# A change to a kernel

A Trainium2 kernel in raw Bass. Each change is traced through the code before it is run; then its result is given, and at the end why.

## The inputs

From the reference program:

~~~python
kernel_name = 'mk_macaron_d1_jaxref_r8_19df3a'
~~~

The reference program's inputs, by name, type and shape:

~~~text
L0_attn_x: float32 [2, 1024, 256]
L0_attn_Wq: float32 [256, 256]
L0_attn_Wk: float32 [256, 256]
L0_attn_Wv: float32 [256, 256]
L0_attn_Wo: float32 [256, 256]
L0_attn_Wg1: float32 [256, 16]
L0_attn_Wg2: float32 [16, 256]
L0_attn_norm_weight: float32 [256]
L0_ffn_gate_weight: float32 [32, 256]
L0_ffn_w1: float32 [32, 128, 256]
L0_ffn_w2: float32 [32, 256, 128]
L0_ffn_w3: float32 [32, 128, 256]
L0_ffn_sw1: float32 [256, 256]
L0_ffn_sw2: float32 [256, 256]
L0_ffn_sw3: float32 [256, 256]
~~~

## The kernel

This version passes the check below. Parts that the changes do not touch are left out, as marked.

~~~python
import itertools
import numpy as np
import concourse.bass as bass
from concourse import mybir
from contextlib import ExitStack
F32 = mybir.dt.float32
F16 = mybir.dt.float16
I32 = mybir.dt.int32
ALU = mybir.AluOpType
ACT = mybir.ActivationFunctionType
AX = mybir.AxisListType
P = 128
# ... lines 13 to 16 left out
E, I = 32, 128
NG, TOPG, TOPK = 8, 3, 6
# ... lines 19 to 23 left out
ST = (T * TOPK + E * (P - 1)) // P
ST += ST % 2
NQ = ST // 2
NB = T * TOPK // P
NP = NB // 2
# ... lines 29 to 33 left out
RX = 8
# ... lines 35 to 39 left out
RY = 2
RA = 2 * RY
# ... lines 42 to 44 left out
TB, KS = 512, SI // P
# ... lines 46 to 49 left out
NOW, LATE = (0, 2), (1, 3)
# ... lines 51 to 60 left out
def begun(value):
    return not isinstance(value, int) or value > 0
def last_of(value, most):
    return min(value, most) if isinstance(value, int) else value
def hold(eng, sem, value, held):
    eng.wait_ge(sem, value)
    eng.sem_inc(held, 1)
class Chain:
# ... lines 69 to 74 left out
    def loop(self, turns, steps, body, start=0):
        before = self.n
        with self.eng.Fori(start, start + turns) as it:
            self.n, self.k = it * steps + (before - start * steps), 0
            body(it)
            assert self.k == steps, (self.k, steps)
        self.n = before + turns * steps
def program(nc, x_in, w13_in, w2_in, gate_in, sw13_in, sw2_in, wqkv_in, wg1_in, wg2_in, wo_in, nw_in,
            const_in, turn_in, out, table, y_table, columns_table):
    ctx = ExitStack()
    with ctx:
# ... lines 86 to 101 left out
        s_rows, s_yst = [sem(f"s_rows{u}") for u in range(RX)], [sem(f"s_yst{u}") for u in range(RY)]
        e_xp, e_in, e_xt, e_h, e_s, e_g, e_gp, e_gt, e_yp, e_y = (
# ... lines 104 to 152 left out
        def moe(f, combine, share, ring, area, sw13, sw2):
            with ExitStack() as mem:
# ... lines 155 to 163 left out
                rows = [back[:, u * 2 * H:(u + 1) * 2 * H] for u in range(RX)]
# ... lines 165 to 190 left out
                low, first_token, lap = sb("low", [P, NG - TOPG]), sb("first_token", [P, 1]), sb("lap", [P, 2])
# ... lines 192 to 217 left out
                done, read = f * NQ, f * NP
# ... lines 219 to 226 left out
                with nc.Block() as block:
                    @block.sync
                    def _(sp):
# ... lines 230 to 248 left out
                        def store(it, u):
                            m = it * RY + u
                            sp.wait_ge(e_y, done + m * 2 + 2)
                            sp.dma_start(y_table.rearrange("(p t) h -> p t h", t=ST)[:, bass.ds(m * 4, 4), :],
                                         y[u].rearrange("p (t h) -> p t h", h=H)).then_inc(s_yst[u], 16)
                            if f == 1 or u > 0:
                                sp.wait_ge(s_yst[(u - 1) % RY], (it + f * (NQ // 2 // RY) + (u > 0)) * 16)
                            else:
                                sp.wait_ge(s_yst[(u - 1) % RY], it * 16)
                            sp.sem_inc(s_there, 4)
                        turns = NQ // 2 // RY - (f == 0)
                        if f == 0:
                            with sp.Fori(0, FILLS) as it:
                                sp.dma_start(
                                    y_table.rearrange("(p t) h -> p t h", t=ST)[:, bass.ds(it * FILL + ST - FILLS * FILL, FILL), :],
                                    w13[:, 0:FILL * H].rearrange("p (t h) -> p t h", h=H)).then_inc(s_fill, 16)
                                for u in range(RY):
                                    store(it, u)
                            sp.wait_ge(s_fill, FILLS * 16)
                        with sp.Fori(0 if f else FILLS, turns) as it:
                            for u in range(RY):
                                store(it, u)
                        if f == 0:
                            sp.wait_ge(e_h, NQ - EDGE)
# ... lines 273 to 276 left out
                        for u in range(RY):
                            sp.wait_ge(s_yst[u], (f + 1) * (NQ // 2 // RY) * 16)
                        sp.sem_inc(s_there, 4)
                        if f == 1:
                            sp.wait_ge(e_h, done + NQ)
# ... lines 282 to 290 left out
                    def _(pool):
# ... lines 292 to 313 left out
                        for q in range(NP):
                            if f == 0 and AHEAD <= q < EDGE + RX + AHEAD:
                                pool.wait_ge(e_xp, q - AHEAD - max(0, q - EDGE - AHEAD) // EDGE + 1)
                            elif AHEAD <= q < EDGE + AHEAD:
                                pool.wait_ge(e_xp, read + q - AHEAD + 1)
                            elif q >= RX:
                                pool.wait_ge(e_xp, read + q - RX + 1)
                            for a in range(2):
                                t = 2 * q + a
                                pool.indirect_dma_start(
                                    out=rows[q % RX][:, a * H:(a + 1) * H], out_offset=None, in_=table,
                                    in_offset=bass.IndirectOffsetOnAxis(ap=slots[:, t:t + 1], axis=0)
                                ).then_inc(s_rows[q % RX], 16)
                        def stored(k):
                            end = pool.value_load(last_of_column[k:k + 1, 0:1], min_val=1, max_val=ST)
                            hold(pool, s_there, end + 4, s_held)
                        pool.wait_ge(s_known, 2)
                        pool.wait_ge(e_xp, read + NP)
                        for n in range(columns):
                            k = TOPK - 1 - n
                            stored(k)
                            for i in range(NT):
                                g = n * NT + i
                                if g >= len(returned):
                                    pool.wait_ge(s_add, g - len(returned) + 1)
                                if f == 0 and g % 2 == 0:
                                    pool.wait_ge(e_h, NQ - NT - 3 + g // 2)
                                pool.indirect_dma_start(
                                    out=returned[g % len(returned)], out_offset=None, in_=y_table,
                                    in_offset=bass.IndirectOffsetOnAxis(
                                        ap=combine[:, i * TOPK + k:i * TOPK + k + 1], axis=0)
                                ).then_inc(s_back[n] if n < TOPK - 1 else s_last[i // 4], 16)
                    @block.scalar
                    def _(act):
                        if f == 0:
                            act.wait_ge(s_half, 1)
                            nc.scalar.activation(start[:, 0:1], half[:, 0:1], ACT.Silu)
                        act.wait_ge(s_c, 32)
                        nc.scalar.mul(first_token[:, :], c("token", 0, 1), float(P))
                        nc.scalar.copy(before16[:, :], c("before"))
                        nc.scalar.copy(v3(iota6, TOPK), wide(c("iota"), TOPK)).then_inc(s_six, 1)
                        for i in range(NT):
                            act.wait_ge(s_tr, i + 1)
                            nc.scalar.copy(xnT[:, :].rearrange("p (c t) -> p c t", c=KC)[:, :, i * P:(i + 1) * P],
                                           bT[i % 2][:, 0:H].rearrange("p (c t) -> p c t", c=KC)).then_inc(s_xt, 1)
                        def silu(it):
                            act.wait_ge(s_h, it + 1)
                            if it:
                                act.wait_ge(s_g, it)
                            for k in range(KS):
                                last = nc.scalar.activation(s1[:, k * TB:(k + 1) * TB], bS[k][:, :], ACT.Silu)
                            last.then_inc(s_si, 1)
                        def exponentials():
                            act.wait_ge(s_d, 1)
                            nc.scalar.activation(wts[:, :], equal[:, :], ACT.Exp).then_inc(s_e, 1)
                        def numbered(i):
                            act.wait_ge(s_oh, i + 1)
                            nc.scalar.activation(oh[i % RO], oh[i % RO], ACT.Copy, scale=c("number", i, i + 1)).then_inc(s_ohs, 1)
                        if f == 0:
                            silu(0)
                        exponentials()
                        for i in range(NT):
                            numbered(i)
                            if f == 0 and i == 2:
                                silu(1)
                        def gate(q, u):
                            act.wait_ge(e_h, done + q + 1)
                            if begun(q - 1):
                                act.wait_ge(e_g, done + q - 1)
                            nc.scalar.activation(two(es[u % 2][:, :]), part(u, 0), ACT.Silu).then_inc(e_s, 1)
                        def output(q, u, lap):
                            act.wait_ge(e_yp, done + q + 1)
                            stored = (f * (NQ // RA) + lap) * 16
                            if u % 2 == 0 and begun(stored):
                                act.wait_ge(s_yst[u // 2], stored)
                            nc.scalar.copy(y[u // 2][:, u % 2 * 2 * H:(u % 2 + 1) * 2 * H], bY[u % 2][:, :]).then_inc(e_y, 1)
                        def columns_of(t, n):
                            _, values = nc.values_load_multi_w_load_instructions(
                                which[0:1, bass.ds(t + ST, n)], engines=[mybir.EngineType.Activation], min_val=0,
# ... lines 393 to 399 stand in the diff
                                last = nc.scalar.copy(xt[u % 2][:, a * H:(a + 1) * H].rearrange("p (k i) -> p k i", k=KC),
                                                      blocks[:, :, bass.ds(column[a], P)])
                            last.then_inc(e_xt, 1)
                        def pairs(q0, lap, n=RA, first=False, more=True):
                            column = columns_of(q0 * 2 + 2, 2 * n if more else 2 * n - 2)
                            for i in range(n):
                                if i < n - 1 or more:
                                    tile_columns(q0 + i + 1, i + 1, column[2 * i:2 * i + 2])
                                gate(q0 + i, i)
                                if i > 1 or not first:
                                    output(q0 + i - 2, (i - 2) % RA, lap - (i < 2))
# ... lines 411 to 421 stand in the diff
                            for it in range(T // TB):
                                silu(it)
                    @block.vector
                    def _(dve):
                        def stats(i):
                            if f == 0 and i % 4 == 0:
                                dve.wait_ge(s_x[i // 4], 16)
                            ch(nc.vector.bn_stats(st[:, 6 * i:6 * i + 6], x[:, i * H:(i + 1) * H]))
                            dve.sem_inc(s_held, 1)
                            nc.vector.bn_aggr(mv[:, 2 * i:2 * i + 2], st[:, 6 * i:6 * i + 6]).then_inc(s_var, 1)
                        def norm(i):
                            if i % 2 == 0:
                                dve.wait_ge(s_rstd, i // 2 + 1)
                            nc.vector.tensor_scalar(xn[:, i * H:(i + 1) * H], x[:, i * H:(i + 1) * H],
                                                    mv[:, 2 * i:2 * i + 1], rs[:, i:i + 1],
                                                    ALU.subtract, ALU.mult).then_inc(s_xn, 1)
                        stats(0)
                        stats(1)
                        for i in range(0, NT, 2):
                            if i + 2 < NT:
                                stats(i + 2)
                                stats(i + 3)
                            norm(i)
                            norm(i + 1)
                        lg = bL[:, 0:E16]
                        def found(out, val, n, pad, k):
                            for i in range(NT):
                                last = nc.vector.max(top[:, 8 * i:8 * i + 8], val[:, pad * i:pad * i + n])
                            ch(last)
                            ch(nc.vector.tensor_copy(v3(top[:, :], 8)[:, :, k:8],
                                                     low[:, 0:8 - k].unsqueeze(1).broadcast_to([P, NT, 8 - k])))
                            for i in range(NT):
                                last = nc.vector.match_replace(out[:, pad * i:pad * (i + 1)], top[:, 8 * i:8 * i + 8],
                                                               val[:, pad * i:pad * (i + 1)], 3e38)
                            ch(last)
                        def by_group(ap):
                            return ap.rearrange("p (t g e) -> p t g e", g=NG, e=EG)
                        dve.wait_ge(s_lg, NT)
                        dve.wait_ge(s_low, 1)
                        ch(nc.vector.tensor_reduce(v3(group, PADG)[:, :, 0:NG], by_group(lg), AX.X, ALU.max))
                        found(group_out, group, NG, PADG, TOPG)
                        ch(nc.vector.tensor_scalar(group_out, group_out, -3e38, None, ALU.add))
                        ch(nc.vector.tensor_tensor(
                            v3(val, PADE)[:, :, 0:E].rearrange("p t (g e) -> p t g e", e=EG), by_group(lg),
                            v3(group_out, PADG)[:, :, 0:NG].unsqueeze(3).broadcast_to([P, NT, NG, EG]), ALU.add))
                        found(val_out, val, E, PADE, TOPK)
                        nc.vector.tensor_scalar(v3(msk16[:, :], E), v3(val_out, PADE)[:, :, 0:E], 3e38, None, ALU.is_equal
                                                ).then_inc(s_chosen, 1)
                        ch(nc.vector.tensor_reduce(red[:, :], v3(lg, E), AX.X, ALU.max))
                        nc.vector.tensor_tensor(v3(equal[:, :], E), v3(lg, E), wide(red[:, :], E), ALU.subtract
                                                ).then_inc(s_d, 1)
                        def product(it):
                            dve.wait_ge(s_si, it + 1)
                            if it > 1:
                                dve.wait_ge(s_y, (it - 1) * 2)
                            for k in range(KS):
                                last = nc.vector.tensor_tensor(gTs[it % 2][:, k * TB:(k + 1) * TB], s1[:, k * TB:(k + 1) * TB],
                                                               bS[KS + k][:, :], ALU.mult)
                            last.then_inc(s_g, 1)
                        dve.wait_ge(s_tot, 1)
                        ch(nc.vector.tensor_copy(count[:, :], bIdx[:, 0:E]))
                        ch(nc.vector.tensor_scalar(inti[:, 0:E], count[:, :], float(P - 1), None, ALU.add))
                        ch(nc.vector.tensor_scalar(inti[:, 0:E], inti[:, 0:E], -P, None, ALU.bitwise_and))
                        ch(nc.vector.tensor_tensor_scan(first_row[:, :], ones[:, 0:E], count[:, :], 0.0, ALU.mult, ALU.add))
                        ch(nc.vector.scalar_tensor_tensor(first_row[:, :], first_row[:, :], 1.0, count[:, :], ALU.add, ALU.subtract))
# ... lines 487 to 529 left out
                        for n in range(1, NB // RR + 1):
                            ch(nc.vector.tensor_scalar(lap[:, n - 1:n], tile_start, float(n * RR * P), float(RR * P),
                                                       ALU.is_ge, ALU.mult))
                        for n in range(1, NB // RR + 1):
                            ch(nc.vector.tensor_tensor(tile_start, tile_start, lap[:, n - 1:n], ALU.subtract))
# ... lines 535 to 555 left out
                        def add_shared(v):
                            first = its[v // 2] * (TB // P) + v % 2 * 2
                            at = slice(first * H, (first + 2) * H)
                            dve.wait_ge(s_y, v + 1)
                            nc.vector.scalar_tensor_tensor(x[:, at], bYs[v % len(bYs)][:, :], 0.5, x[:, at], ALU.mult, ALU.add
                                                           ).then_inc(s_yc, 1)
                        if f == 0:
                            for v in range(2 * len(its)):
                                add_shared(v)
                        def copy_in(q, u, at):
                            dve.wait_ge(e_xp, read + q + 1)
                            if begun(q - 1):
                                dve.wait_ge(e_xt, done + q - 1)
                            new = bX[u % 2][:, :].rearrange("p (a k i) -> p k a i", a=2, k=KC)
                            last = nc.vector.tensor_copy(
                                blocks[:, :, bass.ds(at, 2 * P)].rearrange("p k (a i) -> p k a i", a=2), new)
                            if isinstance(q, int) and q and q % (RR // 2) == 0:
                                last = nc.vector.tensor_copy(blocks[:, :, RR * P:SPAN], new[:, :, 0])
                            last.then_inc(e_in, 1)
                        def multiply(q, u):
                            dve.wait_ge(e_s, done + q + 1)
                            if begun(q - 1):
                                dve.wait_ge(e_gp, done + q - 1)
                            nc.vector.tensor_tensor(two(eg[u % 2][:, :]), two(es[u % 2][:, :]), part(u, 1), ALU.mult
                                                    ).then_inc(e_g, 1)
                        def copy_mid(q, u):
                            dve.wait_ge(e_gp, done + q + 1)
                            if begun(q - 1):
                                dve.wait_ge(e_yp, done + q - 1)
                            nc.vector.tensor_copy(egT[u % 2][:, :], bG[u % 2][:, 0:2 * P]).then_inc(e_gt, 1)
                        def weights():
                            dve.wait_ge(s_e, 1)
                            ch(nc.vector.tensor_reduce(red2[:, :], v3(wts[:, :], E), AX.X, ALU.add))
                            ch(nc.vector.tensor_tensor(wts[:, :], wts[:, :], msk16[:, :], ALU.mult))
                            ch(nc.vector.tensor_reduce(red[:, :], v3(wts[:, :], E), AX.X, ALU.add))
                            ch(nc.vector.scalar_tensor_tensor(red[:, :], red2[:, :], 1e-20, red[:, :], ALU.mult, ALU.add))
                            ch(nc.vector.reciprocal(red[:, :], red[:, :]))
                            ch(nc.vector.tensor_scalar(red[:, :], red[:, :], 0.5, None, ALU.mult))
                            ch(nc.vector.tensor_tensor(v3(wts[:, :], E), v3(wts[:, :], E), wide(red[:, :], E), ALU.mult))
                        def shares(k):
                            ch(nc.vector.tensor_tensor(v3(equal[:, :], E), v3(place[:, :], E),
                                                       v3(top[:, :], 8)[:, :, k:k + 1].broadcast_to([P, NT, E]), ALU.is_equal))
                            ch(nc.vector.tensor_tensor(equal[:, :], equal[:, :], wts[:, :], ALU.mult))
                            ch(nc.vector.tensor_reduce(v3(share[:, :], TOPK)[:, :, k], v3(equal[:, :], E), AX.X, ALU.add))
                        def add_row(n, i):
                            k, g = TOPK - 1 - n, n * NT + i
                            if n < TOPK - 1:
                                dve.wait_ge(s_back[n], NT * 16)
                            else:
                                dve.wait_ge(s_last[i // 4], NT // 4 * 16)
                            if n:
                                dve.wait_ge(s_add, g - NT + 1)
                            if f == 0:
                                dve.wait_ge(s_yc, 2 * len(its))
                            elif n > 3:
                                dve.wait_ge(s_yc, 2 if n == 4 else 4 if i < NT // 2 else 8)
                            nc.vector.scalar_tensor_tensor(
                                x[:, i * H:(i + 1) * H], returned[g % len(returned)], share[:, i * TOPK + k:i * TOPK + k + 1],
                                x[:, i * H:(i + 1) * H], ALU.mult, ALU.add).then_inc(s_add, 1)
                        def pairs(q0, n, at=None, first=False, final=False):
                            for i in range(n):
                                q = q0 + i
                                if first and i == 1:
                                    weights()
                                if first and 2 <= i < 2 + TOPK:
                                    shares(i - 2)
                                if at is not None:
# ... lines 623 to 628 stand in the diff
                                if final:
                                    for g in range(i * 2 * NT // n, (i + 1) * 2 * NT // n):
                                        add_row(g // NT, g % NT)
                        for q in range(2):
                            copy_in(q, q, q * 2 * P)
                        pairs(0, EDGE, first=True)
                        at, laps = EDGE, [n * RR // 2 - 2 for n in range(1, NB // RR + 1)] + [NP - 2]
                        for end_of in laps:
                            with dve.Fori(0, (end_of - at) // 2) as it:
                                pairs(it * 2 + at, 2, at=it * 4 * P + (at + 2) % (RR // 2) * 2 * P)
                            pairs(end_of, 2)
                            at = end_of + 2
                        with dve.Fori(0, (NQ - EDGE - NP) // 2) as it:
                            pairs(it * 2 + NP, 2)
                        pairs(NQ - EDGE, EDGE, final=True)
                        copy_mid(NQ - 1, NQ - 1)
                        if f == 1:
                            def add_rows(n, a=0, b=NT):
                                for i in range(a, b):
                                    add_row(n, i)
                            def shared_of(a, b):
                                for v in range(a, b):
                                    add_shared(v)
                            add_rows(2)
                            product(0)
                            add_rows(3)
                            product(1)
                            dve.wait_ge(s_add, 4 * NT)
                            shared_of(0, 2)
                            add_rows(4)
                            product(2)
                            dve.wait_ge(s_add, 5 * NT)
                            shared_of(2, 4)
                            product(3)
                            add_rows(5, 0, NT // 2)
                            shared_of(4, 8)
                            add_rows(5, NT // 2, NT)
                    @block.tensor
                    def _(pe):
                        def transpose_tile(i):
                            pe.wait_ge(s_xn, i + 1)
                            if i > 1:
                                pe.wait_ge(s_xt, i - 1)
                            for k in range(KC):
                                last = nc.tensor.transpose(bT[i % 2][:, k * P:(k + 1) * P],
                                                           xn[:, i * H + k * P:i * H + (k + 1) * P], ident)
                            last.then_inc(s_tr, 1)
                        def logits(i):
                            pe.wait_ge(s_xt, i + 1)
                            for k in range(KC):
                                last = nc.tensor.matmul(bL[:, i * E:(i + 1) * E], xnT[:, k * T + i * P:k * T + (i + 1) * P],
                                                        gate[:, k * E:(k + 1) * E],
                                                        start=(k == 0), stop=(k == KC - 1))
                            last.then_inc(s_lg, 1)
                        def shared_in(it, tokens):
                            if it == 0:
                                pe.wait_ge(s_shared, (f + 1) * 32)
                            else:
                                pe.wait_ge(s_g, it)
                            for m in range(2 * KS):
                                for k in range(KC):
                                    last = nc.tensor.matmul(
                                        bS[m][:, :], sw13[:, k * 2 * SI + m * P:k * 2 * SI + (m + 1) * P],
                                        tokens[:, k * T + its[it] * TB:k * T + (its[it] + 1) * TB],
                                        start=(k == 0), stop=(k == KC - 1))
                            last.then_inc(s_h, 1)
                        def results(v):
                            pe.wait_ge(s_g, v // 2 + 1)
                            if v >= len(bYs):
                                pe.wait_ge(s_yc, v - len(bYs) + 1)
                            for i in (2 * v % 4, 2 * v % 4 + 1):
                                for k in range(KS):
                                    last = nc.tensor.matmul(bYs[v % len(bYs)][:, i % 2 * H:(i % 2 + 1) * H],
                                                            gTs[v // 2 % 2][:, k * TB + i * P:k * TB + (i + 1) * P],
                                                            sw2[:, k * H:(k + 1) * H],
                                                            start=(k == 0), stop=(k == KS - 1))
                            last.then_inc(s_y, 1)
                        def ranks():
                            pe.wait_ge(s_chosen, 1)
                            pe.wait_ge(s_low, 1)
                            pe.wait_ge(s_six, 1)
                            for j in range(NT):
                                last = nc.tensor.matmul(bIdx[:, 0:E], ones16[:, :], msk16[:, j * E:(j + 1) * E],
                                                        start=(j == 0), stop=(j == NT - 1))
                            last.then_inc(s_tot, 1)
                            nc.tensor.matmul(bPos[:, 0:E16], before16[:, :], msk16[:, :],
                                             start=True, stop=False, skip_group_check=True)
                            for j in range(NT - 1):
                                cols = msk16[:, j * E:(j + 1) * E]
                                last = nc.tensor.matmul(v3(bPos[:, (j + 1) * E:E16], E), ones16[:, :],
                                                        cols.unsqueeze(1).broadcast_to([P, NT - 1 - j, E]),
                                                        start=False, stop=(j == NT - 2), skip_group_check=True)
                            last.then_inc(s_pos, 1)
                        def tokens_of_slots(i):
                            pe.wait_ge(s_ohh, i + 1)
                            pe.wait_ge(s_ohs, i + 1)
                            for k in range(TOPK):
                                last = nc.tensor.matmul(
                                    bIdx[:, 0:NB], v3(oh[i % RO], TOPK)[:, :, k], v3(ohh[i % RO], TOPK)[:, 0:NB, k],
                                    start=(i == 0 and k == 0), stop=(i == NT - 1 and k == TOPK - 1))
                            last.then_inc(s_idx, 1)
                        pe.wait_ge(s_c, 32)
                        for i in range(NT + 1):
                            if i < NT:
                                transpose_tile(i)
                            if i:
                                logits(i - 1)
                        if f == 0:
                            shared_in(0, xnT)
                        ranks()
                        if f == 0:
                            shared_in(1, xnT)
                        for i in range(NT):
                            tokens_of_slots(i)
                            if f == 0 and i in (8, 13):
                                results(i // 5 - 1)
                        pe.wait_ge(s_own, 1)
                        nc.tensor.matmul(bPos[:, 0:2 * ST], ones[:, 0:P], own[:, 0:2 * ST], start=True, stop=True).then_inc(s_which, 1)
                        pe.wait_ge(s_slots, 1)
                        pe.wait_ge(s_own, 2)
                        nc.tensor.transpose(bIdx[:, 0:P], most[:, :], ident).then_inc(s_which, 1)
                        if f == 0:
                            results(2)
                            results(3)
                            pe.wait_ge(s_yc, 2)
                        def experts_of(t, n):
                            _, values = nc.values_load_multi_w_load_instructions(
                                which[0:1, bass.ds(t, n)], engines=[mybir.EngineType.PE], min_val=0, max_val=E - 1,
                                skip_runtime_bounds_check_because="at most the last expert")
                            return list(values)
# ... lines 759 to 765 stand in the diff
                                                               rows[u][:, a * H + k * P:a * H + (k + 1) * P], ident)
                            last.then_inc(e_xp, 1)
                        def up(q, u, expert):
                            pe.wait_ge(e_xt, done + q + 1)
                            if begun(q - 1):
                                pe.wait_ge(e_g, done + q - 1)
                            for a in range(2):
                                for k in range(KC):
                                    last = nc.tensor.matmul(
                                        bH[u % 2][:, a * 2 * I:(a + 1) * 2 * I],
                                        xt[u % 2][:, a * H + k * P:a * H + (k + 1) * P],
                                        w13[:, bass.ds(expert[a] * WE + k * 2 * I, 2 * I)],
                                        start=(k == 0), stop=(k == KC - 1))
                            last.then_inc(e_h, 1)
                        def transpose_mid(q, u):
                            pe.wait_ge(e_g, done + q + 1)
                            if begun(q - 1):
                                pe.wait_ge(e_gt, done + q - 1)
                            for a in range(2):
                                last = nc.tensor.transpose(bG[u % 2][:, a * P:(a + 1) * P], eg[u % 2][:, a * I:(a + 1) * I], ident)
                            last.then_inc(e_gp, 1)
                        def down(q, u, expert):
                            pe.wait_ge(e_gt, done + q + 1)
                            if begun(q - 1):
                                pe.wait_ge(e_y, done + q - 1)
                            for a in range(2):
# ... lines 792 to 800 stand in the diff
                                if i % 4 == 0:
                                    known.update((2 * i + a, v) for a, v in enumerate(experts_of(q * 2, 8)))
                                if first and i == 1:
                                    pe.wait_ge(s_known, 2)
                                up(q, i, [known[2 * i], known[2 * i + 1]])
                                if i or not first:
                                    transpose_mid(q - 1, i + 1)
                                if first and i == 2 and f == 0:
                                    pe.wait_ge(s_yc, 2 * len(its))
                                if i > 1 or not first:
                                    down(q - 2, i, [known[2 * i - 4], known[2 * i - 3]])
                            return known
                        pe.wait_ge(s_known, 1)
                        transpose_in(0, 0, 0)
                        transpose_in(1, 1, 0)
                        if f == 0:
                            pe.wait_ge(s_big, N_BIG * 16)
                        pairs(0, 0, first=True)
# ... lines 819 to 829 stand in the diff
                            late_products(area, sw13, 0, 0).then_inc(s_h, 1)
                        if f == 1:
                            pe.wait_ge(s_again, 16)
                            shared_in(0, again)
                            pe.wait_ge(e_y, done + NQ)
                            for it in range(1, T // TB):
                                shared_in(it, again)
                                results(2 * it - 2)
                                results(2 * it - 1)
                            results(6)
                            results(7)
                return s_there, (s_h, s_si, s_g, s_y, s_yc)
        def attention(share, back, back_ok, gather_rows, all_there, shared, area, sw13, sw2, staged, ring):
            with ExitStack() as mem:
                def sb(name, shape, dt=F32):
                    return mem.enter_context(nc.sbuf_tensor(f"{name}_a", shape, dt))
                def pair(name, width, rows=P):
                    return [sb(f"{name}{b}", [rows, width]) for b in range(B)]
                def sem(name):
                    return ctx.enter_context(nc.semaphore(f"a_{name}"))
                st, mv, shift = pair("st", 6), pair("mv", 2), pair("shift", 1)
                power, root = pair("power", HEADS + 1), pair("root", HEADS + 1)
                free = RB * REST * H
                xn, xt = [[ring[:, free + k * H:free + (k + 1) * H] for k in (n, n + 1)] for n in (0, 2)]
                assert free + 4 * H <= (NB % RR + 1) * P
                wg = sb("wgate", [P, KC * H])
                turn, own = [sb("turn", [P, 4 * H]), sw13], sb("own", [P, OWN_W])
                qk, swap, rot = sb("qk", [P, 2 * H]), sb("swap", [P, 2 * H]), pair("rot", 2 * H)
                qT, kx = pair("qT", H), [[staged[:, (2 * q + b) * H:(2 * q + b + 1) * H] for b in range(B)] for q in range(2)]
                score, vz = [area[:, b * HEADS * P:(b + 1) * HEADS * P] for b in range(B)], pair("vz", HEADS * SLOT)
                sg, u, state = (pair(n, H) for n in ("sg", "u", "state"))
                sq, spread = sw2[:, 0:H], sw2[:, H:2 * H]
                late_s1 = area[:, KC * len(LATE) * TB:KC * (len(LATE) + 1) * TB]
                late_gT = [area[:, KC * (len(LATE) + 1) * TB:KC * (len(LATE) + 2) * TB], staged]
                wqkv, wo, nw = sb("wqkv", [P, KC * QKV]), sb("wo", [P, KC * H]), sb("nw", [P, KC])
                wg1, wg2 = sb("wg1", [HEADS, H]), sb("wg2", [HEADS, H])
                turn_ok = [sem(f"turn{b}") for b in range(B)]
                in_ok, low_ok, wo_ok = sem("in"), sem("low"), sem("wo")
                zero_ok, own_ok, scaled_ok, wg_ok = sem("zero"), sem("own"), sem("scaled"), sem("wg")
                sum_ok = sem("sum")
                (add_ok, mv_ok, var_ok, root_ok, shift_ok, xn_ok, xT_ok, xt_ok, qkp_ok, silu_ok, cos_ok, swap_ok, rot_ok,
                 tt_ok, kq_ok, sp_ok, sm_ok, v_ok, vz_ok, g_ok, sg_ok, o_ok, u_ok, sq_ok, ms_ok, eps_ok, spread_ok, wide_ok, y_ok,
                 p_ok, xa_ok) = (
                    sem(n) for n in ("add mv var root shift xn xT xt qkp silu cos swap rot tt kq sp sm v vz  g sg o u sq "
                                     "ms eps spread wide y p xa").split())
                bS, bQK, bVG, bXP, bO = bank[0:4], bank[4], bank[5], bank[6], bank[7]
                bTT = bank[0]
                bLate, bLateY = bank[0:4], (bank[5], bank[7], bank[1], bank[2])
                late_h, late_si, late_g, late_y, late_yc = shared
                H0, Y0 = len(NOW), 2 * len(NOW)
                def c_(name, a=0, b=None):
                    o, w = CONST[name]
                    return own[:, o - OWN + a:o - OWN + (w if b is None else b)]
                def heads(ap):
                    return ap.rearrange("p (h d) -> p h d", d=HD)
                def slots_of(ap):
                    return ap.rearrange("p (a q w) -> p a q w", q=2, w=SLOT)[:, :, :, 0:HD]
                def tile_of(j):
                    return j // B, j % B
                def x_of(j):
                    n, b = tile_of(j)
                    return x[:, (n + b * CH) * H:(n + b * CH + 1) * H]
                def at(stage, j):
                    if 0 <= j < NT:
                        stage(j, j % B)
# ... lines 895 to 899 left out
                with nc.Block() as block:
# ... lines 901 to 923 left out
                    def _(pool):
# ... lines 925 to 931 left out
                        def roots(j):
# ... lines 933 to 935 left out
                            pool.wait_ge(var_ok, last_of(j + 5, NT))
# ... lines 937 to 940 left out
                            if j > -3:
                                pool.wait_ge(xn_ok, last_of(j + 3, NT))
                                pool.wait_ge(shift_ok, last_of(j + 3, NT))
# ... lines 944 to 957 left out
                    def _(pe):
# ... lines 959 to 1088 left out
                        def project_o(j, b):
                            pe.wait_ge(y_ok, j + 1)
                            pe.wait_ge(xt_ok, last_of(j + 4, NT))
# ... lines 1092 to 1237 left out
                    def _(dve):
# ... lines 1239 to 1337 left out
                        def late_add(v):
                            first = LATE[v // 2] * (TB // P) + v % 2 * 2
                            at = slice(first * H, (first + 2) * H)
# ... lines 1341 to 1472 left out
~~~

## The check

Each version is built for the chip and then run in the instruction-level simulator with its race detector on. The run must end, and the outputs must be finite and agree with the reference within bounds. A version can fail by a data race, a semaphore race, a deadlock, NaN or inf, wrong values, a read of memory that it has not written, or a refusal by the build. The simulator fills memory that was never written with NaN and refuses most reads of bytes that still belong to an earlier tile. The race detector takes semaphore waits and drains, with what follows from them, as order. Queue order serves between TensorE's matmuls and transposes, except in the row-tile case below; on another engine it does not order a compute instruction's write after an earlier compute instruction's read, whatever the distance. It also counts as data races, when nothing orders them, two engines on one PSUM bank and 32-partition quadrant, reads included; two matmuls from different row tiles of one tiling mode into one bank and quadrant; and two Pool instructions in which different Q7 cores both read or both write the same 16 partitions, the cores being counted from each operand's start partition. A wait on an engine's compute instruction covers its earlier compute instructions. Most reads of SBUF or PSUM bytes last written under another tensor's name are refused, padding included.

## Change 1, to the kernel above

~~~diff
--- before.py
+++ after.py
@@ -393,7 +393,7 @@
                                 max_val=RR * P - 1, skip_runtime_bounds_check_because="within the ring")
                             return list(values)
                         def tile_columns(q, u, column):
-                            act.wait_ge(e_in, read + last_of(q + 1, NP))
+                            act.wait_ge(e_in, done + q + 1)
                             if begun(q - 1):
                                 act.wait_ge(e_h, done + q - 1)
                             for a in range(2):
@@ -411,11 +411,9 @@
                         act.wait_ge(s_known, 1)
                         tile_columns(0, 0, columns_of(0, 2))
                         pairs(0, 0, first=True)
-                        with act.Fori(0, NP // RA - 2) as it:
+                        with act.Fori(0, NQ // RA - 2) as it:
                             pairs(it * RA + RA, it + 1)
-                        pairs(NP - RA, NP // RA - 1)
-                        for q in range(NP, NQ, RA):
-                            pairs(q, q // RA, more=q + RA < NQ)
+                        pairs(NQ - RA, NQ // RA - 1, more=False)
                         for u in range(2):
                             output(NQ - 2 + u, RA - 2 + u, NQ // RA - 1)
                         if f == 1:
@@ -623,6 +621,8 @@
                                     copy_in(q + 2, i, at + i * 2 * P)
                                 elif isinstance(q, int) and q + 2 < NP:
                                     copy_in(q + 2, i, (q + 2) % (RR // 2) * 2 * P)
+                                elif not isinstance(q, int) or q + 2 < NQ:
+                                    dve.sem_inc(e_in, 1)
                                 multiply(q, i)
                                 if i or not first:
                                     copy_mid(q - 1, i + 1)
@@ -759,7 +759,7 @@
                         def transpose_in(q, u, lap):
                             pe.wait_ge(s_rows[u], (f * (NP // RX) + lap + 1) * 32)
                             if begun(q - 1):
-                                pe.wait_ge(e_in, read + q - 1)
+                                pe.wait_ge(e_in, done + q - 1)
                             for a in range(2):
                                 for k in range(KC):
                                     last = nc.tensor.transpose(bX[u % 2][:, a * H + k * P:a * H + (k + 1) * P],
@@ -792,9 +792,9 @@
                                 last = nc.tensor.matmul(bY[u % 2][:, a * H:(a + 1) * H], egT[u % 2][:, a * I:(a + 1) * I],
                                                         w2[:, bass.ds(expert[a] * H, H)], start=True, stop=True)
                             last.then_inc(e_yp, 1)
-                        def pairs(q0, lap, more=True, first=False):
+                        def pairs(q0, lap, n=RX, more=True, first=False):
                             known = {} if first else {i - 4: v for i, v in enumerate(experts_of(q0 * 2 - 4, 4))}
-                            for i in range(RX):
+                            for i in range(n):
                                 q = q0 + i
                                 if more and not (isinstance(q, int) and q + 2 >= NP):
                                     transpose_in(q + 2, (i + 2) % RX, lap + (i + 2) // RX)
@@ -819,11 +819,12 @@
                         with pe.Fori(0, NP // RX - 2) as it:
                             pairs(it * RX + RX, it + 1)
                         pairs(NP - RX, NP // RX - 1)
-                        for q in range(NP, NQ, RX):
-                            known = pairs(q, 0, more=False)
+                        with pe.Fori(0, (NQ - NP) // 4) as it:
+                            pairs(it * 4 + NP, 0, n=4, more=False)
+                        known = experts_of(NQ * 2 - 4, 4)
                         transpose_mid(NQ - 1, NQ - 1)
-                        down(NQ - 2, NQ - 2, [known[2 * RX - 4], known[2 * RX - 3]])
-                        down(NQ - 1, NQ - 1, [known[2 * RX - 2], known[2 * RX - 1]])
+                        down(NQ - 2, NQ - 2, known[0:2])
+                        down(NQ - 1, NQ - 1, known[2:4])
                         if f == 0:
                             pe.wait_ge(s_here, 16)
                             pe.wait_ge(e_in, NP)
~~~

### Trace

**1. The hunks in order.**
- ACT `tile_columns`: the wait on `e_in` changes from `read + last_of(q + 1, NP)` to `done + q + 1`.
- ACT driver: the unrolled pairs from NP to NQ join the `Fori`, and one tail call `pairs(NQ - RA, ...)` stays.
- DVE `pairs`: a new branch `dve.sem_inc(e_in, 1)` where there is nothing to copy in.
- PE `transpose_in`: the base of its `e_in` wait goes from `read` to `done`.
- PE `pairs`: the trip length becomes the parameter `n`.
- PE driver: the unrolled tail becomes a `Fori` of four-pair turns, and the expert numbers for the last two pairs are reloaded.

No buffer, bank or shape is new.

**2. Constants.** `NOW, LATE = (0, 2), (1, 3)` with TB = 512 give T = 2048 and NT = 16. Then NB = 2048·6/128 = 96 and NP = 48. ST = (12288 + 4064)//128 = 127, made even to 128, so NQ = 64. RA = 4 and RX = 8. EDGE and RR are in lines left out.

**3. Does `e_in` rise by exactly NQ per call of `moe`?**
- `copy_in` for q = 0 and 1 gives two increments.
- `pairs(0, EDGE, first=True)` has integer q and copies q+2.
- Each lap's `Fori` has `at` set and copies; each `pairs(end_of, 2)` has integer q.
- At end_of = NP − 2 = 46, q+2 is 48 and 49. The test `q + 2 < NP` fails, the new test `q + 2 < NQ` holds, and there are two bare increments.
- In the loop from NP, q is not an integer and `at` is None, so each q gives one bare increment.
- In `pairs(NQ - EDGE, EDGE, final=True)` the increments run up to q = 61; q = 62 and 63 give none.

Bare increments cover q = 46..61, which is 16. With 48 copies the total is 64 = NQ. At f = 1 the count starts at 64 = `done`, so the new base agrees.

**4. Can the ACT wait deadlock?** `tile_columns(q)` needs `done + q + 1`, produced by DVE at its iteration q − 2, before `multiply(q - 2)`. For q = 48 that is iteration 46. To arrive there DVE needs `multiply(45)`, which waits for `e_s` 46, and `copy_mid(44)`. ACT issues `gate(45)` after `tile_columns(46)`, which is before `tile_columns(48)`. The last, `tile_columns(63)`, needs 64 and DVE gives it at iteration 61, which needs `gate(60)`, issued after `tile_columns(61)`. No cycle closes.

**5. ACT loop bounds.** 14 turns with q0 = it·4 + 4 cover 4..59. The first turn has lap 1, a middle turn it = 7 has q0 = 32 and lap 8 = 32/4, and the last has q0 = 56 and lap 14. The tail has q0 = 60 and lap 15. The prefetch in the last turn takes `columns_of(114, 8)`, slots 114..121, for pairs 57..60. The tail takes `columns_of(122, 6)`, slots 122..127. The index is offset by ST, so it ends at 2·ST, which the `bPos[:, 0:2 * ST]` matmul covers in width. `gate` sees only larger q, so the symbolic `begun` yields true, as the numbers require: q − 1 ≥ 3. At it = 0, i < 2, lap − 1 = 0 gives a wait for f·16·16, met already.

**6. PE loop.** (64 − 48)/4 = 4 turns, q0 = 48, 52, 56, 60. `known` takes keys −4..−1 from slots 2·q0 − 4, which are pairs q0−2 and q0−1. At i = 0 `experts_of(q * 2, 8)` fills keys 0..7, enough for i = 0..3. `down(q - 2, 0, ...)` uses −4 and −3, pair q0 − 2. The parity u = i equals that of q, since q0 is a multiple of four, so `bH`, `bG` and `bY` alternate correctly. `more=False` skips `transpose_in` before its test. After the loop `experts_of(124, 4)` gives pairs 62 and 63, and `known[0:2]` and `known[2:4]` match them.

**7. `transpose_in`.** It runs for q ≤ 47 and waits for at most `done + 46`. Bare increments come after `copy_in(47)` in the DVE stream, and `copy_in(47)` waits for `e_xp` of `transpose_in(47)`. So the wait there can only be met by copies.

**8. Can a bare increment stand in for the last copy?** `copy_in(47)` is issued at DVE iteration 45, ending in `last.then_inc(e_in, 1)`. Then come `multiply(45)`, `copy_mid(44)`, and at iteration 46 `dve.sem_inc(e_in, 1)`. `tile_columns(47)` waits for `done + 48`. The copies 0..46 plus one bare increment also reach 48. The Trainium skill's PSUM page warns that an increment on a sequencer-only instruction can fire while earlier engine work is still in flight. Do the waits between cover the copy? `multiply(45)` waits for `gate(45)`, which is issued after `tile_columns(46)` and so needs `copy_in(46)` only. `copy_mid(44)` waits for `transpose_mid(44)`, which needs `multiply(44)`, issued before `copy_in(47)`. Neither wait reaches `copy_in(47)`.

**9. How the check sees that.** The stated rule, for compute instructions, is that a wait on an engine's compute instruction covers its earlier compute instructions, and both increments are issued by the same engine in one stream. If `sem_inc` counts as such an instruction, the increments are in order and the wait at 48 covers the copy. If the checker treats it as a sequencer event apart from DVE's pipe, the wait at 48 can be met by different increments. The printed code offers no other semaphore mixing a bare increment with engine increments where a wait depends on it; `s_held` has no printed wait. The point stays open, with the check's own rule leaning toward order.

**10. Later reads.** For q ≥ 48 the threshold exceeds 48, so it is at least as late as before under the same rule. The retained `pe.wait_ge(e_in, NP)` at f = 0 comes after `down(63)`, whose wait on `e_gt` 64 covers `copy_mid(63)` and all earlier DVE work; `e_in` already stands at 64 there.

**11. Weighing.** Counts, loops, laps and expert slots agree, and no cycle was found. The riskiest new access is ACT's read of `blocks` in `tile_columns(47)`. It is closed by `act.wait_ge(e_in, done + q + 1)` only if DVE's `sem_inc` stays behind `copy_in(47)`. The forecast is a pass, with a semaphore race on `e_in` as the chief alternative.

Verdict before the run: it passes the check (chance of passing: 60 in 100).

### Result

The version failed with a semaphore race.

~~~text
SemaphoreRace: Activation (I-992) waits for semaphore $118 e_in >= 48, which can be met by DVE (I-1779) (incremented it to 48) and also by DVE (I-1794) (incremented it to 49): on hardware the wait may pass after either.
~~~

## Trying a fix

Step 8 found it. Activation's wait for `e_in >= 48` is that of `tile_columns(47)` at f = 0; I-1779 is `copy_in(47)`, and I-1794 is the first bare `dve.sem_inc(e_in, 1)`, reaching 49. Each bare increment needs a DVE wait for the count before it.

~~~diff
--- before.py
+++ after.py
@@ -623,4 +623,5 @@
                                     copy_in(q + 2, i, (q + 2) % (RR // 2) * 2 * P)
                                 elif not isinstance(q, int) or q + 2 < NQ:
+                                    dve.wait_ge(e_in, done + q + 2)
                                     dve.sem_inc(e_in, 1)
                                 multiply(q, i)
~~~

At q = 46 the new wait asks for `done + 48`, which `copy_in(47)` supplies, so the increment to 49 follows it. Each later wait counts the bare increment before it, up to 63 before 64. Totals are unchanged, and only earlier DVE work is awaited, so no cycle is added. The remaining risks are the wait and increment on one semaphore side by side and a fault that the first one hid in the new loops; neither looks likely. Chance of passing: 87 in 100.

The patched version passed the check.

The run confirms that the added wait removes the race and closes no cycle; the patched version was not run on a chip. It cures the fault: DVE gives up only the freedom to run past `copy_in(47)` before it lands. "Each bare increment needs a DVE wait" is too wide: only the one at q = 46 follows a copy, and the 15 later ones already stand behind its wait.

## Why change 1 failed

The message names the two increments that can meet the wait, and the Trainium skill's PSUM page gives the rule behind it: semaphore operations are sequencer instructions, and a sequencer waits only for dispatch. An increment that a wait did not count, and that can supply the awaited value in place of a counted one, is safe only when it is ordered after the wait or after the increments that the wait counted. Before the change only `copy_in` raised `e_in`, and `last_of(q + 1, NP)` capped the wait. A chip could read stale columns; whether it would is not run.

The trace in hindsight. Step 8 reached the very pair and showed that neither intervening wait covers `copy_in(47)`. Step 9 then left it open but leaned toward order: "both increments are issued by the same engine in one stream" is its argument, and it let "a wait on an engine's compute instruction covers its earlier compute instructions" stretch to `dve.sem_inc(e_in, 1)`. That instruction is run by the sequencer, so issue order gives no completion order.

The printed `store` shows the needed form: `sp.wait_ge(s_yst[(u - 1) % RY], ...)` stands before `sp.sem_inc(s_there, 4)`.

Step 10's "at least as late as before under the same rule" and step 11's forecast rest on the same assumption. The counts in steps 3, 5 and 6 hold on recounting.

To carry over. When a change adds a bare `sem_inc` to a semaphore that engine instructions also raise, check for each awaited value whether the bare increment can supply it before the last engine increment lands; issue order does not prevent that. A wait or a drain before it does, if it orders the bare increment after the increments that the awaited value counts, or after the wait for that value.
